# A change to a kernel

A Trainium2 kernel in raw Bass. Each change is traced through the code before it is run; then its result is given, and at the end why.

## The inputs

From the reference program:

~~~python
kernel_name = 'mk_decoder_preln_d1_seqx_r8_259a26'
~~~

The reference program's inputs, by name, type and shape:

~~~text
x: float32 [32, 64, 256]
ctx_2048: float32 [32, 64, 256]
L0_attn_Wq: float32 [256, 256]
L0_attn_Wk: float32 [256, 256]
L0_attn_Wv: float32 [256, 256]
L0_attn_Wo: float32 [256, 256]
L0_xattn_Wq: float32 [256, 256]
L0_xattn_bq: float32 [256]
L0_xattn_Wkv: float32 [256, 512]
L0_xattn_bkv: float32 [512]
L0_xattn_Wp: float32 [256, 256]
L0_xattn_bp: float32 [256]
L0_ffn_gate: float32 [8, 256]
L0_ffn_expert_bias: float32 [8]
L0_ffn_w1: float32 [8, 128, 256]
L0_ffn_w2: float32 [8, 256, 128]
L0_ffn_w3: float32 [8, 128, 256]
L0_ffn_shared_w1: float32 [128, 256]
L0_ffn_shared_w2: float32 [256, 128]
L0_ffn_shared_w3: float32 [128, 256]
~~~

## The kernel

This version passes the check below. Parts that the changes do not touch are left out, as marked.

~~~python
from contextlib import ExitStack
import numpy as np
import concourse.bass as bass
from concourse import mybir
F32 = mybir.dt.float32
BF16 = mybir.dt.bfloat16
F16 = mybir.dt.float16
U16 = mybir.dt.uint16
I32 = mybir.dt.int32
ALU = mybir.AluOpType
ACT = mybir.ActivationFunctionType
AX = mybir.AxisListType
P = 128
D = 256
C = D // P
H = 16
HD = D // H
G = 4
E = 8
EG = 4
F = 128
NTOK = 32 * 64
T = NTOK // P
SEQ = 64
# ... lines 25 to 31 stand in the diff
FOLDED = (1, 2, 5, 6, 9, 10, 13, 14)
LN255 = float(np.log(255.0))
MAGIC = 1.5 * 2.0 ** 23
FLOOR = 1e-8
MARK = 3e38
UNIT = 2.0 ** -24
class Tile:
    def __init__(self, idx):
        self.idx, self.par = idx, idx % 2
    def __add__(self, n):
        return Tile(self.idx + n)
    def starts(self):
        return self.idx == 0
    def exists(self):
        return 0 <= self.idx < T
    def count(self, n, extra=0):
        return self.idx * n + extra
    def due(self, n, extra=0):
        return self.idx * n + extra if self.idx * n + extra > 0 else None
    def pairs(self, n, extra=0):
        return self.idx // 2 * n + extra
def over_tiles(body):
    for t in range(T + 2):
        body(Tile(t))
def layer_kernel(nc, a):
    with ExitStack() as ctx:
        def sb(name, shape, dt=F32):
            return ctx.enter_context(nc.sbuf_tensor(name, shape, dt))
        def sem(name):
            return ctx.enter_context(nc.semaphore(name))
        ident = sb("ident", [P, P])
        ident_bf = sb("ident_bf", [P, P], BF16)
        ident_f16 = sb("ident_f16", [P, P], F16)
# ... lines 65 to 72 left out
        w_xq = sb("w_xq", [P, C, D])
        b_xq = sb("b_xq", [1, D])
        early = sb("early", [P, 4 * D])
        w_kv = early[:].rearrange("p (c n) -> p c n", c=C)
        b_k = sb("b_k", [1, D])
        b_v = sb("b_v", [P, C])
        w_p = sb("w_p", [P, C, D])
        b_p = sb("b_p", [1, D])
        w_gate = sb("w_gate", [P, C, E])
        b_expert = sb("b_expert", [P, E])
        w_s1 = sb("w_s1", [P, C, F])
        w_s3 = sb("w_s3", [P, C, F])
        w_s2 = sb("w_s2", [F, D])
        w_1 = sb("w_1", [P, E, C, F], BF16)
        w_3 = sb("w_3", [P, E, C, F], BF16)
        w_2 = sb("w_2", [F, E, D], BF16)
        v_max = sb("v_max", [P, C])
        v_scale = sb("v_scale", [P, C])
        v_inv = sb("v_inv", [P, C])
        k_scale = sb("k_scale", [P, 2 * H])
        k_inv = sb("k_inv", [P, 2 * H])
        keys = sb("keys", [P, H // 2, NTOK], BF16)
        values = sb("values", [P, T, H // 2, 3, HD], F16)
        def beside_zeros(buf, i, h):
            j = h // G % 2
            return buf[:, i, G * (h // (2 * G)) + h % G, j:j + 2, :].rearrange("p a d -> p (a d)")
        score = sb("score", [P, RING, NTOK])
# ... lines 100 to 106 stand in the diff
        v_tq = prob_t[:, 0:2].rearrange("p r a b -> p r (a b)")
        w_stage = prob_t[:, 2:4].rearrange("p r a b -> p (r a b)").bitcast(F32).rearrange("p (e n) -> p e n", e=E)
        prob_sum = sb("prob_sum", [P, 2, H])
        queries = sb("queries", [P, 2, H // 2, P], BF16)
        q_neg = sb("q_neg", [P, 2, H])
        x_in = sb("x_in", [P, 2, D])
        x_one = sb("x_one", [P, 2, D])
        x_two = sb("x_two", [P, D])
        x_out = sb("x_out", [P, D])
        stats = sb("stats", [P, 3, 6])
        mean_var = sb("mean_var", [P, 3, 2])
        var_eps = sb("var_eps", [P, 3])
        rstd = sb("rstd", [P, 3])
        shift = sb("shift", [P, 3])
        normed = sb("normed", [P, 3, D])
        normed_t = sb("normed_t", [P, 3, C, P])
        qk = sb("qk", [P, 2 * H, HD])
        qk_sin = sb("qk_sin", [P, 2 * H, HD])
        qk_rot = sb("qk_rot", [P, 2 * H, HD])
        v_tok = sb("v_tok", [P, HD, H])
        product = sb("product", [P, 2, G, H, HD])
        folded = sb("folded", [P, 2, G, H, HD // 2])
        hs = sb("hs", [P, H, H])
        hs_max = sb("hs_max", [P, H])
        hs_exp = sb("hs_exp", [P, H, H])
        hs_sum = sb("hs_sum", [P, H])
        hs_inv = sb("hs_inv", [P, H])
        ho = sb("ho", [P, H, HD])
        ho_n = sb("ho_n", [P, H, HD])
        ho_t = sb("ho_t", [P, C, P])
        q_inv = sb("q_inv", [P, H])
        q_parts = sb("q_parts", [P, H, 4, HD], BF16)
        sum_inv = sb("sum_inv", [P, H])
        sum_wide = sb("sum_wide", [P, D])
# ... lines 141 to 159 left out
        def key_bank(u):
            return ps_score[:, u % 3 // 2, u % 3 % 2, :]
# ... lines 162 to 165 left out
        def slot(h, i):
            return (h + i) % 2
        ps_score = ctx.enter_context(nc.psum_tensor("ps_score", [P, 2, 2, KEYS], F32))
        ps_pv = ctx.enter_context(nc.psum_tensor("ps_pv", [P, 512], F32))
        bank = {n: ctx.enter_context(nc.psum_tensor(f"ps_{n}", [P, 512], F32)) for n in (5, 6, 7)}
# ... lines 171 to 173 left out
        bank_bf = {n: bank[n][:, :].bitcast(BF16) for n in bank}
# ... lines 175 to 199 left out
        bias_ready = sem("bias_ready")
        prob_ready = sem("prob_ready")
        turn_made = sem("turn_made")
        turn_kept = sem("turn_kept")
        pv_done = sem("pv_done")
        x_loaded = [sem(f"x_loaded{i}") for i in range(2)]
        ln_stat = [sem(f"ln_stat{i}") for i in range(3)]
        ln_scaled = [sem(f"ln_scaled{i}") for i in range(3)]
        ln_done = [sem(f"ln_done{i}") for i in range(3)]
        ln_turned = [sem(f"ln_turned{i}") for i in range(3)]
        ln_kept = [sem(f"ln_kept{i}") for i in range(3)]
        qkv_made = sem("qkv_made")
        qkv_kept = sem("qkv_kept")
        rope_done = sem("rope_done")
        multiplied = sem("multiplied")
        fold_done = sem("fold_done")
        reduced = sem("reduced")
        hs_shift = sem("hs_shift")
        hs_exped = sem("hs_exped")
        hs_summed = sem("hs_summed")
        ho_done = sem("ho_done")
        ho_turned = sem("ho_turned")
        ho_kept = sem("ho_kept")
        ho_projected = sem("ho_projected")
        one_done = sem("one_done")
        xq_made = sem("xq_made")
        q_chain = sem("q_chain")
        q_turned = sem("q_turned")
        q_kept = sem("q_kept")
        sum_inverted = sem("sum_inverted")
        sum_spread = sem("sum_spread")
        sum_turned = sem("sum_turned")
        xo_kept = sem("xo_kept")
        xo_done = sem("xo_done")
        xo_projected = sem("xo_projected")
        two_done = sem("two_done")
        gate_made = sem("gate_made")
        shared_made = sem("shared_made")
        gate_exped = sem("gate_exped")
        gate_chain = sem("gate_chain")
        last_chain = sem("last_chain")
        gate_spread = sem("gate_spread")
        gate_kept = sem("gate_kept")
        routed_kept = sem("routed_kept")
        shared_tanhed = sem("shared_tanhed")
        shared_chain = sem("shared_chain")
        hidden_made = sem("hidden_made")
        hidden_tanhed = sem("hidden_tanhed")
        hidden_chain = sem("hidden_chain")
        moe_made = sem("moe_made")
        out_done = sem("out_done")
        stored = sem("stored")
        settled = sem("settled")
        def over(ap, n):
            return ap.unsqueeze(2).to_broadcast([P, ap.shape[1], n])
        block = ctx.enter_context(nc.Block())
        @block.sync
        def _(sp):
            def load_x(t):
# ... lines 259 to 261 left out
                sp.dma_start(x_in[:, t.par, :], a["x"][bass.ds(t.idx, 1)].rearrange("o p d -> (o p) d")
                             ).then_inc(x_loaded[t.par], 16)
# ... lines 264 to 268 left out
            for q in range(T // 4):
                sp.dma_start(cond_t[:, :, KEYS * q:KEYS * q + KEYS], a["cond_t"][q]).then_inc(cond_loaded[q], 16)
# ... lines 271 to 295 left out
        def _(pool):
# ... lines 297 to 299 left out
            pool.memset(values[:, :, :, 1, :].rearrange("p a g d -> p (a g) d"), 0.0).then_inc(zeros_set, 1)
# ... lines 301 to 484 left out
                    score_products(3, a)
                if m.exists() and t.exists():
                    choose(m)
                if a.exists():
                    fold(2, a)
                    fold(3, a)
                    fold_more(2, a)
                    fold_more(3, a)
                if m.exists() and t.exists():
                    route(0, m)
                    route(1, m)
                if a.exists():
                    shift_scores(a)
                    value_products(0, a)
                    value_products(1, a)
                    fold(G, a)
                    fold(G + 1, a)
                    fold_more(G, a)
                    fold_more(G + 1, a)
            def all_scores(t):
                for j in range(0, G, 2):
                    score_products(j, t)
                    score_products(j + 1, t)
                    for i in (j, j + 1):
                        fold(i, t)
                    for i in (j, j + 1):
                        fold_more(i, t)
            first, second = Tile(0), Tile(1)
            ln_scale(0, first)
            pool.wait_ge(qkv_loaded, 16 * 4)
            rope(first)
            all_scores(first)
            ln_scale(0, second)
            shift_scores(first)
            value_products(0, first)
            value_products(1, first)
            fold(G, first)
            fold(G + 1, first)
            fold_more(G, first)
            fold_more(G + 1, first)
            value_products(2, first)
            value_products(3, first)
            fold(G + 2, first)
            fold(G + 3, first)
            fold_more(G + 2, first)
            fold_more(G + 3, first)
            norm_ho(first)
            rope(second)
            ln_scale(1, first)
            all_scores(second)
            shift_scores(second)
            ln_scale(0, Tile(2))
            value_products(0, second)
            value_products(1, second)
            fold(G, second)
            fold(G + 1, second)
            fold_more(G, second)
            fold_more(G + 1, second)
            over_tiles(body)
        @block.scalar
        def _(act):
            act.wait_ge(qkv_loaded, 16 * 4)
            act.copy(ident_bf[:], ident[:]).then_inc(ident_cast, 1)
            act.copy(ident_f16[:], ident[:]).then_inc(ident_cast, 1)
            def keep_keys(t):
                act.wait_ge(k_turned, t + 1)
                act.copy(keys[:, :, P * t:P * t + P], ps_pv[:, :].bitcast(BF16).rearrange("p (a q) -> p a q", a=H // 2)
                         ).then_inc(keys_ready, 1)
            def high_part_of_keys(u):
# ... lines 554 to 559 left out
                act.copy(k_parts[:, r, :, :, 0, :].rearrange("p a h d -> p (a h) d"),
                         key_bank(u).rearrange("p (h d) -> p h d", d=HD)).then_inc(k_high, 1)
            def middle_part_of_keys(u):
                r = u % 2
                act.wait_ge(k_rested, u + 1)
                act.copy(k_parts[:, r, :, :, 1, :].rearrange("p a h d -> p (a h) d"),
                         key_bank(u).rearrange("p (h d) -> p h d", d=HD)).then_inc(k_mid, 1)
            def bias_values(u):
                act.wait_ge(vt_product, u + 1)
                c, q = u // 4, u % 4
                act.activation(v_t[:, c, KEYS * q:KEYS * q + KEYS], ps_score[:, 1, 1, :], ACT.Identity,
# ... lines 571 to 582 left out
            def keep_values(w):
                act.wait_ge(v_turned, w + 1)
                act.copy(values[:, 4 * w:4 * w + 4, :, 0::2, :].rearrange("p a g j d -> p (a g) j d"),
                         ps_score[:, w // 2, w % 2, :].bitcast(F16).rearrange("p (g j d) -> p g j d", j=2, d=HD)
# ... lines 587 to 595 left out
            def ln_keep(kind, t):
# ... lines 597 to 599 left out
                if kind == 2:
                    if (due := t.due(2)) is not None:
                        act.wait_ge(routed_kept, due)
                act.copy(normed_t[:, kind].rearrange("p c q -> p (c q)"), bank[5][:, 0:D]).then_inc(ln_kept[kind], 1)
            def keep_qkv(i, t):
                act.wait_ge(qkv_made, t.count(2, i + 1))
                if i == 0:
                    if (due := t.due(4)) is not None:
                        act.wait_ge(rope_done, due)
                    act.copy(qk[:].rearrange("p h d -> p (h d)"), bank[6][:, :]).then_inc(qkv_kept, 1)
                else:
                    if (due := t.due(8)) is not None:
                        act.wait_ge(multiplied, due)
                    act.copy(v_tok[:].rearrange("p d h -> p h d"), heads(own_bank(t)[:, 0:D])).then_inc(qkv_kept, 1)
            def head_exp(t):
                act.wait_ge(hs_shift, t.count(2, 2))
                if (due := t.due(2)) is not None:
                    act.wait_ge(hs_summed, due)
                if (due := t.due(8)) is not None:
                    act.wait_ge(multiplied, due)
                act.activation(hs_exp[:], hs[:], ACT.Exp, scale=HD ** -0.5).then_inc(hs_exped, 1)
            def keep_ho(t):
                act.wait_ge(ho_turned, t.count(1, 1))
                if (due := t.due(1)) is not None:
                    act.wait_ge(ho_projected, due)
                act.copy(ho_t[:].rearrange("p c q -> p (c q)"), bank[5][:, 0:D]).then_inc(ho_kept, 1)
            def keep_queries(t):
                act.wait_ge(q_turned, t.count(1, 1))
                if (due := (t + -1).due(2 * H)) is not None:
                    act.wait_ge(score_made, due)
                act.copy(queries[:, t.par].rearrange("p a q -> p (a q)"), bank_bf[5]).then_inc(q_kept, 1)
            def exp_head(h, t):
                s = h % RING
                act.wait_ge(bias_ready, t.count(H, h + 1))
                if (due := t.due(H, h - RING + 1)) is not None:
                    act.wait_ge(turn_made, due)
                if h == 2 and t.starts():
                    act.wait_ge(k_split, T // 2)
                if h == 0:
                    if (due := (t + -1).due(1)) is not None:
                        act.wait_ge(sum_inverted, due)
                act.activation(prob[:, s, :].bitcast(U16), score[:, s, :], ACT.Exp,
                               bias=exp_bias[:, s:s + 1], scale=-1.0,
                               accum_out=prob_sum[:, t.par, h:h + 1]).then_inc(prob_ready, 1)
            def keep_turned(h, t):
                act.wait_ge(turn_made, t.count(H, h + 1))
                if t.starts() and h == 0:
# ... lines 647 to 655 stand in the diff
                act.wait_ge(pv_done, t.count(H, H))
                if (due := t.due(1)) is not None:
                    act.wait_ge(xo_done, due)
                act.copy(xo_raw[:].rearrange("p c q -> p (c q)"), ps_pv[:, 0:D]).then_inc(xo_kept, 1)
            def keep_one(t):
                act.wait_ge(ln_stat[1], t.count(2, 1))
                if (due := (t + -1).due(1)) is not None:
                    act.wait_ge(xo_projected, due)
                act.copy(x_one[:, t.par, :], one_bank(t)[:, 0:D]).then_inc(one_done, 1)
            def keep_two(t):
                act.wait_ge(ln_stat[2], t.count(2, 1))
                if (due := t.due(1)) is not None:
                    act.wait_ge(out_done, due)
                act.copy(x_two[:], bank[6][:, 0:D]).then_inc(two_done, 1)
            def gate_exponentials(t):
                act.wait_ge(gate_made, t.count(1, 1))
                if (due := t.due(13, -11)) is not None:
                    act.wait_ge(gate_chain, due)
                act.activation(gate_exp[:], bank[5][:, 0:E], ACT.Exp, scale=-1.0).then_inc(gate_exped, 1)
            def shared_tanhs(t):
                act.wait_ge(shared_made, t.count(1, 1))
                if (due := t.due(2)) is not None:
                    act.wait_ge(shared_chain, due)
                act.activation(shared_tanh[:], bank[7][:, 0:P], ACT.Tanh, scale=0.5).then_inc(shared_tanhed, 1)
            def keep_gates(i, t):
                act.wait_ge(gate_spread, t.count(2, i + 1))
                if (due := t.due(2)) is not None:
                    act.wait_ge(routed_kept, due)
                act.copy(gate_wide[:, EG * i:EG * i + EG, :].rearrange("p e q -> p (e q)"), bank[6 + i][:, :]
                         ).then_inc(gate_kept, 1)
            def hidden_tanh(i, t):
                act.wait_ge(hidden_made, t.count(4, 2 * i + 1))
                if (due := t.due(4, 2 * i)) is not None:
                    act.wait_ge(hidden_chain, due)
                act.activation(tanh[:].rearrange("p e q -> p (e q)"), bank[(5, 7)[i]][:, :], ACT.Tanh, scale=0.5
                               ).then_inc(hidden_tanhed, 1)
            def body(t):
                a, n, m, o = t + 2, t + 1, t + -1, t + -2
                late = 2 if t.starts() else 0
                behind = late // 2
                for h in range(H):
                    if o.exists() and h == 1:
                        hidden_tanh(1, o)
                    if m.exists() and h == 15:
                        hidden_tanh(0, m)
                    if t.starts() and h == 2:
                        head_exp(n)
                    if a.exists():
                        if h == 1 + behind:
                            ln_apply(0, x_in[:, a.par, :], a)
                        if h == 2 + behind:
                            ln_keep(0, a)
                        if h == 4 + behind:
# ... lines 709 to 715 stand in the diff
                    if n.exists() and h == 7 + late:
                        keep_ho(n)
                    if n.exists() and h == 8 + late:
                        keep_one(n)
                    if m.exists():
                        if h == 8:
                            ln_apply(2, x_two[:], m)
                        if h == 9:
                            ln_keep(2, m)
                        if h == 10:
                            gate_exponentials(m)
                    if n.exists():
                        if h == 10 + late:
                            ln_apply(1, x_one[:, n.par, :], n)
                        if h == 11 + late:
                            ln_keep(1, n)
                    if m.exists() and h == 12:
                        shared_tanhs(m)
                    if n.exists() and h == 13 + late:
                        keep_queries(n)
                    if m.exists() and t.exists() and h in (13, 14):
                        keep_gates(h - 13, m)
                    if a.exists() and h == 14:
                        head_exp(a)
                    if h >= TURN and t.exists() and h not in DVE_KEEPS:
                        keep_turned(h - TURN, t)
                    if h < TURN and m.exists() and h not in DVE_KEEPS:
# ... lines 743 to 773 left out
        def _(dve):
# ... lines 775 to 876 left out
            def quantise_queries(t):
# ... lines 878 to 880 left out
                dve.tensor_scalar(q_neg[:, t.par, :], q_max, -HD ** -0.5 / 127.0, -FLOOR, ALU.mult, ALU.min
                                  ).then_inc(q_chain, 1)
                dve.wait_ge(q_chain, t.count(5, 2))
                dve.reciprocal(q_inv[:], q_neg[:, t.par, :]).then_inc(q_chain, 1)
                dve.wait_ge(q_chain, t.count(5, 3))
                dve.scalar_tensor_tensor(out=q_float, in0=heads(bank[6][:, 0:D]), scalar=-HD ** -0.5,
                                         in1=over(q_inv[:], HD), op0=ALU.mult, op1=ALU.mult).then_inc(q_chain, 1)
                dve.wait_ge(q_chain, t.count(5, 4))
                if (due := t.due(1)) is not None:
                    dve.wait_ge(q_turned, due)
                dve.tensor_scalar(q_parts[:, :, 0:3, :], q_float.unsqueeze(2).to_broadcast([P, H, 3, HD]),
                                  MAGIC, MAGIC, ALU.add, ALU.subtract).then_inc(q_chain, 1)
            def keep_scores(h, t):
                s = h % RING
                for i in range(2):
                    dve.wait_ge(score_made, t.count(2 * H, 2 * h + i + 1))
                    if i == 0:
                        if h == 0:
                            dve.wait_ge(vt_product, T // 2)
                            dve.wait_ge(k_product, T // 2)
                        if (due := t.due(H, h - RING + 1)) is not None:
                            dve.wait_ge(prob_ready, due)
                        if h == 0:
                            dve.wait_ge(q_chain, t.count(5, 5))
                    dve.tensor_scalar(score[:, s, HALF * i:HALF * i + HALF], ps_score[:, slot(h, i)].rearrange("p b k -> p (b k)"),
                                      q_neg[:, t.par, h:h + 1], None, ALU.mult, ALU.min,
                                      accum_out=low[:, s, i:i + 1]).then_inc(score_kept, 1)
            def bias(h, t):
                dve.wait_ge(score_kept, t.count(2 * H, 2 * h + 2))
                if (due := t.due(H, h - RING + 1)) is not None:
                    dve.wait_ge(prob_ready, due)
                s = h % RING
                dve.tensor_scalar(exp_bias[:, s:s + 1], low[:, s, 0:1], low[:, s, 1:2], LN255, ALU.min, ALU.add
# ... lines 914 to 922 stand in the diff
                dve.wait_ge(prob_ready, t.count(H, H))
                if (due := t.due(2)) is not None:
                    dve.wait_ge(sum_spread, due)
                dve.reciprocal(sum_inv[:], prob_sum[:, t.par, :]).then_inc(sum_inverted, 1)
            def cross_norm(t):
                dve.wait_ge(sum_turned, t.count(1, 1))
                dve.wait_ge(xo_kept, t.count(1, 1))
                if (due := t.due(1)) is not None:
                    dve.wait_ge(xo_projected, due)
                dve.tensor_tensor(xo_t[:].rearrange("p c q -> p (c q)"), bank[5][:, 0:D],
                                  xo_raw[:].rearrange("p c q -> p (c q)"), ALU.mult).then_inc(xo_done, 1)
            def choose_last(t):
                raised, sig, biased, marked, best = (last_gate[:, i, :] for i in range(5))
                dve.wait_ge(gate_exped, t.count(1, 1))
                dve.tensor_scalar(raised, gate_exp[:], 1.0, None, ALU.add).then_inc(last_chain, 1)
                dve.wait_ge(last_chain, 1)
                dve.reciprocal(sig, raised).then_inc(last_chain, 1)
                dve.wait_ge(last_chain, 2)
                dve.scalar_tensor_tensor(out=biased, in0=sig, scalar=1.0, in1=b_expert[:], op0=ALU.mult, op1=ALU.add
                                         ).then_inc(last_chain, 1)
                dve.wait_ge(last_chain, 3)
                dve.max(best, biased).then_inc(last_chain, 1)
                dve.wait_ge(last_chain, 4)
                dve.memset(best[:, 2:8], -MARK).then_inc(last_chain, 1)
                dve.wait_ge(last_chain, 5)
                dve.match_replace(marked, best, biased, MARK).then_inc(last_chain, 1)
                dve.wait_ge(last_chain, 6)
# ... lines 950 to 986 left out
            def loaded(t):
                dve.wait_ge(x_loaded[t.par], t.pairs(16, 16))
            def body(t):
                a, n, m, o = t + 2, t + 1, t + -1, t + -2
                late = 2 if t.starts() else 0
                for h in range(H):
                    if t.exists():
                        keep_scores(h, t)
                    if a.exists():
                        if h == 0:
                            loaded(a)
                            ln_gather(0, x_in[:, a.par, :], a)
# ... lines 999 to 1106 left out
        def _(pe):
            def product_chunks(out, lhs, rhs, start=True, stop=True):
                for c in range(C):
                    mm = pe.matmul(out, lhs[c], rhs[c], start=start and c == 0, stop=stop and c == C - 1)
                return mm
            def turn_two(out, src):
                for c in range(C):
                    mm = pe.transpose(out[:, P * c:P * c + P], src[:, P * c:P * c + P], ident[:])
                return mm
            pe.wait_ge(qkv_loaded, 16 * 4)
            def key_product(u):
                if u - 2 > 0:
                    pe.wait_ge(k_split, u - 2)
                for i in range(2):
# ... lines 1121 to 1124 left out
                    mm = pe.matmul(o, ones_row[:], b_k[:], start=False, stop=True)
                mm.then_inc(k_product, 1)
            def value_product(u):
# ... lines 1128 to 1130 left out
                product_chunks(ps_score[:, 1, 1, :],
                               [w_kv[:, i, D + P * c:D + P * c + P] for i in range(C)],
                               [cond_t[:, i, KEYS * q:KEYS * q + KEYS] for i in range(C)]).then_inc(vt_product, 1)
            def turn_keys(t):
# ... lines 1135 to 1138 left out
                for j in range(H // 2):
                    mm = pe.transpose(ps_pv[:, :].bitcast(BF16)[:, P * j:P * j + P],
                                      k_parts[:, t // 2 % 2, t % 2, 2 * j:2 * j + 2].rearrange("p h a d -> p (h a d)"),
                                      ident_bf[:])
                mm.then_inc(k_turned, 1)
# ... lines 1144 to 1152 left out
            def turn_values(w):
# ... lines 1154 to 1156 left out
                out = ps_score[:, w // 2, w % 2, :].bitcast(F16)
                for i in range(4):
                    for c in range(C):
                        t = 4 * w + i
                        mm = pe.transpose(out[:, D * i + P * c:D * i + P * c + P], v_tq[:, c, P * t:P * t + P],
                                          ident_f16[:])
                mm.then_inc(v_turned, 1)
# ... lines 1164 to 1171 left out
            def queries_or_keys(i, t):
# ... lines 1173 to 1177 left out
                mm = product_chunks(bank[6][:, D * i:D * i + D], [normed_t[:, 0, c, :] for c in range(C)],
                                    [w_qkv[:, c, D * i:D * i + D] for c in range(C)])
                if i == 1:
                    mm.then_inc(qkv_made, 1)
            def own_values(c, t):
                if t.idx < 2:
                    pe.wait_ge(ln_kept[0], t.count(1, 1))
                mm = pe.matmul(own_bank(t)[:, 0:D], normed_t[:, 0, c, :], w_qkv[:, c, 2 * D:3 * D], start=c == 0,
                               stop=c == C - 1)
                if c == C - 1:
                    mm.then_inc(qkv_made, 1)
            def ho_turn(t):
                pe.wait_ge(ho_done, t.count(1, 1))
                if t.starts():
                    pe.wait_ge(qkv_kept, 4)
                turn_two(bank[5], ho_n[:].rearrange("p h d -> p (h d)")).then_inc(ho_turned, 1)
            def ho_project(t):
                pe.wait_ge(ho_kept, t.count(1, 1))
                if (t + 1).exists():
                    pe.wait_ge(qkv_kept, (t + 1).count(2, 2))
                pe.wait_ge(x_loaded[t.par], t.pairs(16, 16))
                product_chunks(one_bank(t)[:, 0:D], [ho_t[:, c, :] for c in range(C)], [w_o[:, c, :] for c in range(C)],
                               stop=False)
                pe.matmul(one_bank(t)[:, 0:D], ident[:], x_in[:, t.par, :], start=False, stop=True).then_inc(ho_projected, 1)
            def xq(t):
                pe.wait_ge(ln_kept[1], t.count(1, 1))
                if (due := (t + -1).due(1)) is not None:
                    pe.wait_ge(two_done, due)
                product_chunks(bank[6][:, 0:D], [normed_t[:, 1, c, :] for c in range(C)],
                               [w_xq[:, c, :] for c in range(C)], stop=False)
                pe.matmul(bank[6][:, 0:D], ones_row[:], b_xq[:], start=False, stop=True).then_inc(xq_made, 1)
            def q_turn(t):
                pe.wait_ge(q_chain, t.count(5, 5))
                for j in range(H // 2):
                    mm = pe.transpose(bank_bf[5][:, P * j:P * j + P],
                                      q_parts[:, 2 * j:2 * j + 2].rearrange("p h a d -> p (h a d)"), ident_bf[:])
                mm.then_inc(q_turned, 1)
            def scores(h, i, t):
                if h == 0:
                    pe.wait_ge(q_kept, t.count(1, 1))
                if (due := t.due(2 * H, 2 * h + (0 if i == 0 else -1))) is not None:
                    pe.wait_ge(score_kept, due)
                if i == 1 and (due := t.due(H, h - TURN)) is not None:
                    pe.wait_ge(turn_kept, due)
                rows = slice(P // 2 * (h % 2), P // 2 * (h % 2) + 3 * HD)
                for b in range(2):
                    k0 = HALF * i + KEYS * b
                    mm = pe.matmul(ps_score[:, slot(h, i), b, :], queries[rows, t.par, h // 2, :],
                                   keys[rows, h // 2, k0:k0 + KEYS], start=True, stop=True)
                mm.then_inc(score_made, 1)
            def turn(h, t):
                pe.wait_ge(prob_ready, t.count(H, h + 1))
                pe.wait_ge(score_kept, min(t.count(2 * H, 2 * (h + TURN) + 1), T * 2 * H))
                if (due := t.due(H, h - 1)) is not None:
                    pe.wait_ge(turn_kept, due)
                out = ps_score[:, slot(h + TURN, 2)].rearrange("p b k -> p (b k)").bitcast(F16)
                for i in range(T):
# ... lines 1235 to 1250 stand in the diff
            def sum_turn(t):
                pe.wait_ge(sum_spread, t.count(2, 2))
                for c in range(C):
                    mm = pe.transpose(bank[5][:, P * c:P * c + P], sum_wide[:, P * c:P * c + P], ident[:])
                mm.then_inc(sum_turned, 1)
            def xo_project(t):
                pe.wait_ge(xo_done, t.count(1, 1))
                if (t + 3).exists():
                    pe.wait_ge(qkv_kept, (t + 3).count(2, 1))
                if (due := t.due(1)) is not None:
                    pe.wait_ge(out_done, due)
                pe.wait_ge(one_done, t.count(1, 1))
                out = bank[6][:, 0:D]
                product_chunks(out, [xo_t[:, c, :] for c in range(C)], [w_p[:, c, :] for c in range(C)], stop=False)
                pe.matmul(out, ident[:], x_one[:, t.par, :], start=False, stop=False)
                pe.matmul(out, ones_row[:], b_p[:], start=False, stop=True).then_inc(xo_projected, 1)
            def gate_and_shared(i, t):
                xt = [normed_t[:, 2, c, :] for c in range(C)]
                if i == 0:
                    pe.wait_ge(ln_kept[2], t.count(1, 1))
                    product_chunks(bank[5][:, 0:E], xt, [w_gate[:, c, :] for c in range(C)]).then_inc(gate_made, 1)
                    if (t + 2).exists():
                        pe.wait_ge(one_done, (t + 2).count(1, 1))
                    product_chunks(bank[7][:, 0:P], [w_s1[:, c, :] for c in range(C)], xt)
                else:
                    product_chunks(bank[7][:, P:2 * P], [w_s3[:, c, :] for c in range(C)], xt).then_inc(shared_made, 1)
            def spread_gates(i, t):
                if (t + 1).exists():
                    pe.wait_ge(gate_chain, t.count(13, 13))
                else:
                    pe.wait_ge(last_chain, 7)
                pe.wait_ge(two_done, t.count(1, 1))
                if i == 1:
                    pe.wait_ge(shared_chain, t.count(2, 2))
                for e in range(EG):
                    mm = pe.matmul(bank[6 + i][:, P * e:P * e + P], routed_gate[:, EG * i + e:EG * i + e + 1]
                                   .to_broadcast([P, P]), ident[:], start=True, stop=True)
                mm.then_inc(gate_spread, 1)
            def experts(i, j, t):
                b = ((5, 6), (7, 5))[i][j]
                pe.wait_ge(routed_kept, t.count(2, i + 1))
                if i == 0 and j == 0:
                    if t.starts():
                        pe.wait_ge(stage_cast, 3)
                    if (t + 2).exists():
                        pe.wait_ge(q_kept, (t + 2).count(1, 1))
                if i == 1 and j == 1:
                    pe.wait_ge(hidden_chain, t.count(4, 2))
                w = (w_1, w_3)[j]
                for e in range(EG):
                    mm = product_chunks(bank[b][:, P * e:P * e + P], [w[:, EG * i + e, c, :] for c in range(C)],
                                        [routed_t[:, EG * i + e, c, :] for c in range(C)])
                mm.then_inc(hidden_made, 1)
            def experts_out(t):
                pe.wait_ge(shared_chain, t.count(2, 2))
                pe.wait_ge(hidden_chain, t.count(4, 2))
                out = bank[6][:, 0:D]
                pe.matmul(out, shared_h[:], w_s2[:], start=True, stop=False)
                for e in range(E):
                    if e == EG:
                        pe.wait_ge(hidden_chain, t.count(4, 4))
                    mm = pe.matmul(out, expert_h[:, e, :], w_2[:, e, :], start=False, stop=(e == E - 1))
                mm.then_inc(moe_made, 1)
            def body(t):
                a, n, m, o = t + 2, t + 1, t + -1, t + -2
                late = 2 if t.starts() else 0
                behind = late // 2
                for h in range(H):
                    if t.starts() and h == 0:
                        pe.wait_ge(keys_ready, T)
                        pe.wait_ge(values_ready, 2)
                    if t.exists():
# ... lines 1323 to 1333 stand in the diff
                    if t.exists():
                        scores(h, 1, t)
                    if o.exists():
                        if h < 2:
                            experts(1, h, o)
                        if h == 2:
                            experts_out(o)
                    if a.exists():
                        if h == 2 + behind:
                            ln_turn(0, a)
                        if h - behind in (3, 4):
                            queries_or_keys(h - behind - 3, a)
                        if h in (5, 7):
                            own_values((h - 5) // 2, a)
                    if m.exists():
                        if h == 5:
                            sum_turn(m)
                        if h == 6:
                            xo_project(m)
                    if n.exists():
                        if h == 7 + late:
                            ho_turn(n)
                        if h == 8 + late:
                            ho_project(n)
                    if m.exists():
                        if h == 9:
                            ln_turn(2, m)
# ... lines 1361 to 1410 left out
def kernel(x, ctx_2048, L0_attn_Wq, L0_attn_Wk, L0_attn_Wv, L0_attn_Wo, L0_xattn_Wq, L0_xattn_bq,
           L0_xattn_Wkv, L0_xattn_bkv, L0_xattn_Wp, L0_xattn_bp, L0_ffn_gate, L0_ffn_expert_bias,
           L0_ffn_w1, L0_ffn_w2, L0_ffn_w3, L0_ffn_shared_w1, L0_ffn_shared_w2, L0_ffn_shared_w3):
    import concourse.bacc as bacc
# ... lines 1415 to 1423 left out
    inv = (1.0 / np.float32(10000.0) ** (np.arange(0, HD, 2, dtype=np.float32) / HD)).astype(np.float32)
    ang = pos[:, None] * inv[None, :]
    cos = np.repeat(np.cos(ang), 2, axis=1).astype(np.float32)
    sin = np.stack([-np.sin(ang), np.sin(ang)], axis=2).reshape(P, HD).astype(np.float32)
    arrays = {
        "x": np.asarray(x).reshape(T, P, D),
        "cond_t": np.asarray(ctx_2048).reshape(T // 4, KEYS, C, P).transpose(0, 3, 2, 1),
        "w_qkv": chunked(np.concatenate([np.asarray(w).T for w in (L0_attn_Wq, L0_attn_Wk, L0_attn_Wv)], axis=1)),
        "w_o": chunked(np.asarray(L0_attn_Wo).T),
        "w_xq": chunked(L0_xattn_Wq),
        "b_xq": np.asarray(L0_xattn_bq).reshape(1, D),
        "w_kv": chunked(np.concatenate([w_kv[:, :D], w_kv[:, D:][:, turned]], axis=1)),
        "b_k": b_kv[:D].reshape(1, D),
        "b_v": b_kv[D:][turned].reshape(C, P).T,
        "w_p": chunked(np.asarray(L0_xattn_Wp)[turned]),
        "b_p": np.asarray(L0_xattn_bp).reshape(1, D),
        "w_gate": chunked(np.asarray(L0_ffn_gate).T),
        "b_expert": np.broadcast_to(np.asarray(L0_ffn_expert_bias).reshape(1, E), (P, E)),
        "w_1": experts_in(L0_ffn_w1),
        "w_3": experts_in(L0_ffn_w3),
        "w_2": np.asarray(L0_ffn_w2).transpose(2, 0, 1),
        "w_s1": chunked(np.asarray(L0_ffn_shared_w1).T),
        "w_s3": chunked(np.asarray(L0_ffn_shared_w3).T),
        "w_s2": np.asarray(L0_ffn_shared_w2).T,
        "rope_cos": cos,
        "rope_sin": sin,
        "ident": np.eye(P, dtype=np.float32),
# ... lines 1451 to 1457 stand in the diff
    r = run_bass_kernel_spmd(nc, [{f"in_{n}": v for n, v in arrays.items()}], core_ids=[0])
    return r.results[0]["out_0"].reshape(32, SEQ, D)
~~~

## The check

Each version is built for the chip and then run in the instruction-level simulator with its race detector on. The run must end, and the outputs must be finite and agree with the reference within bounds. A version can fail by a data race, a semaphore race, a deadlock, NaN or inf, wrong values, a read of memory that it has not written, or a refusal by the build. The simulator fills memory that was never written with NaN and refuses most reads of bytes that still belong to an earlier tile.

## Change 1, to the kernel above

~~~diff
--- before.py
+++ after.py
@@ -25,7 +25,8 @@
 KEYS = 512
 HALF = NTOK // 2
 RING = 4
-LAG = 4
+KEPT = 6
+LAG = 6
 TURN = 2
 DVE_KEEPS = (2, 5, 7, 10)
 EPS = 1e-5
@@ -100,7 +101,7 @@
         low = sb("low", [P, RING, 2])
         exp_bias = sb("exp_bias", [P, RING])
         prob = sb("prob", [P, RING, NTOK], F16)
-        prob_t = sb("prob_t", [P, RING, T, P], F16)
+        prob_t = sb("prob_t", [P, KEPT, T, P], F16)
         assert RING == 4
         cond_t = score[:, 0:2, :]
         v_t = score[:, 2:4, :]
@@ -647,9 +648,9 @@
                     act.wait_ge(v_turned, T // 4)
                 if t.starts() and h == 2:
                     act.wait_ge(stage_cast, 3)
-                if (due := t.due(H, h - RING + 1)) is not None:
+                if (due := t.due(H, h - KEPT + 1)) is not None:
                     act.wait_ge(pv_done, due)
-                act.copy(prob_t[:, h % RING].rearrange("p k q -> p (k q)").bitcast(I32),
+                act.copy(prob_t[:, h % KEPT].rearrange("p k q -> p (k q)").bitcast(I32),
                          ps_score[:, slot(h + TURN, 2)].rearrange("p b k -> p (b k)").bitcast(I32)
                          ).then_inc(turn_kept, 1)
             def keep_xo(t):
@@ -709,7 +710,7 @@
                             keep_qkv(0, a)
                         if h == 7:
                             keep_qkv(1, a)
-                    if m.exists() and h == 2:
+                    if m.exists() and h == 4:
                         keep_xo(m)
                     if m.exists() and h == 6:
                         keep_two(m)
@@ -914,9 +915,9 @@
                                   ).then_inc(bias_ready, 1)
             def keep_turned(h, t):
                 dve.wait_ge(turn_made, t.count(H, h + 1))
-                if (due := t.due(H, h - RING + 1)) is not None:
+                if (due := t.due(H, h - KEPT + 1)) is not None:
                     dve.wait_ge(pv_done, due)
-                dve.tensor_copy(prob_t[:, h % RING].rearrange("p k q -> p (k q)").bitcast(I32),
+                dve.tensor_copy(prob_t[:, h % KEPT].rearrange("p k q -> p (k q)").bitcast(I32),
                                 ps_score[:, slot(h + TURN, 2)].rearrange("p b k -> p (b k)").bitcast(I32)
                                 ).then_inc(turn_kept, 1)
             def cross_sum(t):
@@ -1235,16 +1236,16 @@
                     mm = pe.transpose(out[:, P * i:P * i + P], prob[:, h % RING, P * i:P * i + P], ident_f16[:])
                 mm.then_inc(turn_made, 1)
             def times_values(h, t):
-                pe.wait_ge(turn_kept, t.count(H, h + 2))
+                pe.wait_ge(turn_kept, t.count(H, h + G))
                 if h == 0:
                     if (due := t.due(1)) is not None:
                         pe.wait_ge(xo_kept, due)
                 first, last = h // G % 2 == 0, h // G % 2 == 1
                 cols = slice(P * (h // (2 * G)), P * (h // (2 * G)) + P)
-                out = [ps_pv[2 * HD * (i % G):2 * HD * (i % G) + 2 * HD, cols] for i in (h, h + 1)]
+                out = [ps_pv[2 * HD * (i % G):2 * HD * (i % G) + 2 * HD, cols] for i in range(h, h + G)]
                 for i in range(T):
-                    for j in range(2):
-                        mm = pe.matmul(out[j], beside_zeros(values, i, h + j), prob_t[:, (h + j) % RING, i, :],
+                    for j in range(G):
+                        mm = pe.matmul(out[j], beside_zeros(values, i, h + j), prob_t[:, (h + j) % KEPT, i, :],
                                        start=(i == 0 and first), stop=(i == T - 1 and last))
                         if i == T - 1:
                             mm.then_inc(pv_done, 1)
@@ -1323,11 +1324,11 @@
                         scores(h, 0, t)
                     if t.starts() and h == 0:
                         pe.wait_ge(values_ready, T // 4)
-                    if t.starts() and h == LAG + 1:
+                    if t.starts() and h == G:
                         pe.wait_ge(zeros_set, 1)
-                    if h > LAG and h % 2 == 1 and t.exists():
+                    if h > LAG and h % G == G - 1 and t.exists():
                         times_values(h - LAG - 1, t)
-                    if h < LAG and h % 2 == 1 and m.exists():
+                    if h < LAG and h % G == G - 1 and m.exists():
                         times_values(H + h - LAG - 1, m)
                     if o.exists() and h == 0:
                         experts(0, 1, o)
@@ -1451,7 +1452,7 @@
         "earlier": np.broadcast_to(np.tril(np.ones((E, E), np.float32), -1), (P, E, E)),
     }
     arrays = {n: np.ascontiguousarray(v) for n, v in arrays.items()}
-    nc = bacc.Bacc("TRN2", target_bir_lowering=False, num_devices=1)
+    nc = bacc.Bacc("TRN2", target_bir_lowering=False, num_devices=1, dynamic_dma_scratch_size=8192)
     aps = {n: nc.dram_tensor(f"in_{n}", v.shape, F32, kind="ExternalInput").ap() for n, v in arrays.items()}
     aps["out"] = nc.dram_tensor("out_0", (T, P, D), F32, kind="ExternalOutput").ap()
     layer_kernel(nc, aps)
~~~

### Trace

**Step 1, the hunks.**
- Constants: `KEPT = 6` is new and `LAG` goes from 4 to 6.
- `prob_t` grows from `RING` (4) to `KEPT` (6) slots.
- ACT `keep_turned`: the `pv_done` wait and the slot index use `KEPT`.
- ACT body: `keep_xo(m)` moves from h == 2 to h == 4.
- DVE `keep_turned`: same edit as on ACT.
- PE `times_values`: four heads per call instead of two, waiting `turn_kept` at `h + G`, with slot `(h + j) % KEPT`.
- PE body: `zeros_set` is awaited at h == 4, and calls come at h % 4 == 3.
- Host: `dynamic_dma_scratch_size=8192` is passed.

**Step 2, space.** One slot is 16 * 128 * 2 = 4096 bytes per partition, so two more slots add 8192. The Trainium skill gives a 16 KiB per-partition reserve for DMA-descriptor scratch; 8192 there returns 8192 if that is the default the builder used. Growth and return cancel, but the total cannot be formed because buffers are left out. The printed loads are on `sp`, which is not the software descriptor path. No refusal is visible.

**Step 3, aliases of `prob_t`.** `v_tq` is slots 0:2 and `w_stage` slots 2:4. The new slots 4 and 5 carry no alias. Head 2 on ACT still waits `stage_cast` 3 before touching slot 2. Heads 0 to 3 of the first tile land where they did before, and heads 4 and 5 land in fresh memory written by `keep_turned` before any read.

**Step 4, which heads `times_values` gets.** With LAG 6, `h > LAG and h % G == G - 1` holds at h = 7, 11, 15, giving heads 0, 4, 8. `h < LAG` holds at h = 3, giving 16 + 3 - 7 = 12 on the previous tile. All 16 heads are covered once. `zeros_set` at h = 4 precedes the first call at h = 7.

**Step 5, PSUM flags.** Within a call, `out[j]` starts at partition 32 * j, one quadrant each. Heads 0-3 have `first`, and heads 4-7 continue on columns 0:128 and stop; heads 8-15 repeat on 128:256. In one quadrant only one group is open at a time, and the clear by head 8 comes after heads 0 and 4 have finished. Nothing is lost.

**Step 6, `turn_kept` count.** ACT and DVE both increment it. Can count 4 be reached without head 3, through head 4? `scores(6, 1)` waits `turn_kept` 4 before head 4 could have been turned (step 7 places `turn`), so at h = 7 the four heads are surely kept. For `times_values(12, m)` the wait is 16 of that tile, and `scores(2, 1)` of the next tile already waited the same number. This closes.

**Step 7, where `turn` stands on PE.** Its call is in left-out lines, yet its place follows from waits. `turn(0, t)` waits `score_kept` at 2 * 2 + 1 = 5 within the tile, so `scores(2, 0)` must come earlier on PE. `scores(3, 1)` waits `t.due(H, h - TURN)` = 16t + 1, so head 0 must be turned and kept before it. The kernel prints everything from `scores(h, 0, t)` to `scores(h, 1, t)`, and no `turn` is between. So `turn(0, t)` is issued during h = 2, or at the latest before `scores(3, 0)`, and therefore before `times_values(12, t - 1)` at h = 3. By the same reasoning `turn(1, t)` needs `scores(3, 0)` and falls after that call.

**Step 8, slot reuse inside a tile.** Head 6 writes slot 0, last used by head 0. Its wait is 6 - 6 + 1 = 1 within the tile, and `pv_done` 1 means head 0's last matmul is done. Head 11 waits 6, so head 5 is done. Inside a tile the formula is right.

**Step 9, slot reuse across tiles.** Does `h % KEPT` continue over the tile edge? With four slots, 16 % 4 = 0, so it did. Now 16 % 6 = 4. Heads 12, 13, 14, 15 of tile 0 sit in slots 0, 1, 2, 3. Head 0 of tile 1 again takes slot 0, whose last occupant is head 12.
The wait for head 0 of tile 1 is `t.due(H, h - KEPT + 1)` = 16 + 0 - 5 = 11. Head 12's reads are done only at `pv_done` 13. The call for heads 8 to 11, at h = 15 of tile 0, raises `pv_done` to 12, which passes 11.
The call for heads 12 to 15 of tile 0 is at h = 3 of tile 1. Head 0 of tile 1 is copied out by DVE: ACT skips h = 2, since 2 is in `DVE_KEEPS`, and the copy's own waits are `turn_made` 17 and `pv_done` 11. Both are met before h = 3 on PE.

**Step 10, does anything else order that pair?** For the write to come after, DVE would need `pv_done` 13 or more, or another count that PE raises after those reads; it has `pv_done` 11 and `turn_made` 17, both raised before them. For it to come before, PE would need a wait that includes head 0's copy. Before `times_values(12, 0)` reads, PE waits `turn_kept` at 12 + 4 = 16, which is the old tile's count, and `scores(3, 0)` waits `score_kept` at 32 + 6 = 38, reached by DVE's `keep_scores(2, 1)`. That is called first in h = 2 of DVE's body, ahead of a copy that needs `turn(0, 1)`. The first PE wait that includes the copy, `turn_kept` 17 in `scores(3, 1)`, is after the reads. So a DVE write of `prob_t[:, 0]` and PE matmul reads of `prob_t[:, 12 % 6]` are unordered. The engines are independent processors, as the Trainium skill states, with only semaphores between them.

**Step 11, the neighbours.** Head 1 of tile 1 writes slot 1, holding head 13, with wait 12, which is likewise too low. However, `turn(1, 1)` follows the h = 3 call on PE, and the skill says matmuls complete in program order, so `turn_made` 18 covers it. Heads 2 and 3 are covered the same way. Only head 0 is exposed, at each tile edge.

**Step 12, hang check.** `keep_xo(m)` at h = 4 waits all 16 of `pv_done`, supplied by the h = 3 call. `times_values(0)` at h = 7 waits `xo_kept`, which comes at h = 4. Head 6, at h = 8, waits the call of h = 7. Head 10, at h = 12, waits 5, from the call at h = 11. No cycle shows in the printed lines.

**Step 13, weighing.** Space, flags, counts and progress close. The six-slot ring restarts at slot 0 each tile while its wait assumes an unbroken run, so at the first tile edge DVE may overwrite head 12's turned probabilities while PE has yet to read them. The values would also be wrong when the copy wins, but the unordered pair exists on every schedule and the race detector should meet it first. The forecast is a data race on `prob_t` slot 0.

Verdict before the run: it fails with a data race (chance of passing: 4 in 100).

### Result

The version failed with a data race.

~~~text
RaceCondition: Single-core race (core 0)
WRITE(prob_t) without proper synchronization with prior op READ(prob_t) which is PE instruction #829, but this WRITE is only synchronized with PE instructions through #826.
Prior Instruction I-10549 :  PE Matmult wait:S[turn_kept]>=16 out=[dt.float32@ps_pv_set+128:[[512, 32], [1, 128]]] in=[dt.float16@prob_t_set:[[12288, 128], [1, 128]], dt.float16@values_set+208:[[6144, 128], [1, 32]]] start_tensor_calc=False stop_tensor_calc=False tile_size=(128, 32) tile_position=(0, 0) 
Current Instruction I-6273 : DVE TensorCopy wait:S[pv_done]>=11 out=[dt.int32@prob_t_set:[[6144, 128], [1, 1024]]] in=[dt.int32@ps_score_set:[[2048, 128], [1, 1024]]]  update:S[turn_kept]++1
~~~

## Trying a fix

Step 9 found this: DVE I-6273 copies head 0 of tile 1 into slot 0 at `pv_done` 11, while I-10549 is a head 12 read needing 13. Index slots by `t.count(H, ...)` at both copies and the read, matching the existing running-count waits.

~~~diff
--- before.py
+++ after.py
@@ -651,5 +651,5 @@
                 if (due := t.due(H, h - KEPT + 1)) is not None:
                     act.wait_ge(pv_done, due)
-                act.copy(prob_t[:, h % KEPT].rearrange("p k q -> p (k q)").bitcast(I32),
+                act.copy(prob_t[:, t.count(H, h) % KEPT].rearrange("p k q -> p (k q)").bitcast(I32),
                          ps_score[:, slot(h + TURN, 2)].rearrange("p b k -> p (b k)").bitcast(I32)
                          ).then_inc(turn_kept, 1)
@@ -918,5 +918,5 @@
                 if (due := t.due(H, h - KEPT + 1)) is not None:
                     dve.wait_ge(pv_done, due)
-                dve.tensor_copy(prob_t[:, h % KEPT].rearrange("p k q -> p (k q)").bitcast(I32),
+                dve.tensor_copy(prob_t[:, t.count(H, h) % KEPT].rearrange("p k q -> p (k q)").bitcast(I32),
                                 ps_score[:, slot(h + TURN, 2)].rearrange("p b k -> p (b k)").bitcast(I32)
                                 ).then_inc(turn_kept, 1)
@@ -1246,5 +1246,5 @@
                 for i in range(T):
                     for j in range(G):
-                        mm = pe.matmul(out[j], beside_zeros(values, i, h + j), prob_t[:, (h + j) % KEPT, i, :],
+                        mm = pe.matmul(out[j], beside_zeros(values, i, h + j), prob_t[:, t.count(H, h + j) % KEPT, i, :],
                                        start=(i == 0 and first), stop=(i == T - 1 and last))
                         if i == T - 1:
~~~

Running head g reuses the slot of g - 6, whose reads finish at `pv_done` g - 5, exactly the existing wait. Head 16 takes slot 4, last used by head 10, so 11 suffices. Tile 0 keeps its slots, preserving the aliases; space and counts stay unchanged. Head 18 waits for 13 from the h = 3 call, before its copy is needed, so no cycle appears. The remaining risk is another fault, likely in left-out lines around the later `keep_xo`. Chance of passing: 90 in 100.

The patched version passed the check.

The pass confirms that slots numbered by the running head close the race and that no fault hid behind it; the patched version was not run on a chip. The patch cures the fault: it changes addresses only, adds no wait, and gives up neither the six slots nor the four-head calls. No other printed line indexes `prob_t` by head. The forecast's doubt about left-out lines around the later `keep_xo` was a guess, and the pass shows no fault there. The three edits were tested only together.

## Why change 1 failed

The rule that decides the case: where nothing else orders the write after the old reads, the reuse wait must count the reads of that slot's last occupant. A wait of the form `h - KEPT + 1` on the running count does so for every head only if the slot index runs over that same count or, where it restarts, the inner trip count is a multiple of the slot count. It comes from the code's arithmetic; the Trainium skill adds that engines run independently, ordered only by semaphores.

Before the change, 16 % 4 = 0 kept the restarted ring unbroken, and head 0's wait was 16 + 0 - 3 = 13.

A chip would be harmed: the copy can overwrite probabilities PE has yet to read (not run).

The trace in hindsight. The forecast was right. Step 9 decided it, by finding that the slot index breaks at the tile edge while the wait does not, and step 10 closed the other routes of ordering; both hold.

The result settles that the build accepts the larger `prob_t` with `dynamic_dma_scratch_size=8192`, left open in step 2.

The place of `turn` in step 7 was deduced from waits, since the call is left out; the gap from #826 to #829 fits it. The DVE call of `keep_turned` is left out too and was inferred from `DVE_KEEPS`; the message bears it out. The pass of the patched version shows no hang, as step 12 expected.

To carry over. When a ring's slot count changes in a loop nested in tiles, check that the inner trip count is a multiple of it. If not, number the slots by the same running count as the reuse wait, or make each wait count the reads of the slot's real last occupant, unless another wait already orders the write after them.
